# Batch 0's gate columns folded into the QKV projection, with the normalisation pipeline moved one step earlier and the slot fill split into pieces

A Trainium2 kernel in Tile, reviewed for correctness before it was run.

## The reference

~~~python
import numpy as np
import jax
import jax.numpy as jnp
def _softmax(x, axis=-1):
    return jax.nn.softmax(x, axis=axis)
def _gelu(x):
    return jax.nn.gelu(x, approximate=True)
def _silu(x):
    return jax.nn.silu(x)
def _sigmoid(x):
    return jax.nn.sigmoid(x)
def _layernorm(x, axis=-1, eps=1e-05):
    m = jnp.mean(x, axis=axis, keepdims=True)
    v = jnp.var(x, axis=axis, keepdims=True)
    return (x - m) / jnp.sqrt(v + eps)
def _scatter_add(tgt, idx, src, axis=0):
    return tgt.at[idx].add(src)
def _segment_sum(src, seg, n):
    return jax.ops.segment_sum(src, seg, n)
kernel_name = 'mk_prb_d1_jaxref_r4_92c536'
def setup_inputs(seed: int=0):
    np.random.seed(seed)
    _w = jnp.asarray
    def _L0_attn_setup():
        import jax, jax.numpy as jnp
        import numpy as np
        EMBED_DIM = 256
        NUM_HEADS = 16
        HEAD_DIM = EMBED_DIM // NUM_HEADS
        ROPE_BASE = 10000.0
        def rotate_half(x):
            d = x.shape[-1] // 2
            x1, x2 = (x[..., :d], x[..., d:])
            return jnp.concatenate((-x2, x1), axis=-1)
        key = jax.random.key(seed)
        k_x, k_wqkv, k_bqkv, k_wo, k_bo = jax.random.split(key, 5)
        C = EMBED_DIM
        x = jax.random.normal(k_x, (4, 512, C), dtype=jnp.float32)
        s = 1.0 / np.sqrt(C)
        W_qkv = jax.random.uniform(k_wqkv, (C, 3 * C), minval=-s, maxval=s, dtype=jnp.float32)
        b_qkv = jax.random.uniform(k_bqkv, (3 * C,), minval=-s, maxval=s, dtype=jnp.float32)
        W_out = jax.random.uniform(k_wo, (C, C), minval=-s, maxval=s, dtype=jnp.float32)
        b_out = jax.random.uniform(k_bo, (C,), minval=-s, maxval=s, dtype=jnp.float32)
        return {'x': x, 'W_qkv': W_qkv, 'b_qkv': b_qkv, 'W_out': W_out, 'b_out': b_out}
    _L0_attn_in = _L0_attn_setup()
    def _L0_ffn_setup():
        import jax, jax.numpy as jnp
        import numpy as np
        B, S, H = (2, 256, 256)
        E, F = (16, 128)
        G, TOPK_G, TOPK = (4, 2, 4)
        N_SHARED = 2
        ROUTE_SCALE = 1.0
        FS = N_SHARED * F
        def _gate(x, w_gate):
            T = x.shape[0]
            scores = jax.nn.sigmoid(x @ w_gate.T)
            sv = scores.reshape(T, G, E // G)
            group_scores = jax.lax.top_k(sv, 2)[0].sum(-1)
            top_groups = jax.lax.top_k(group_scores, TOPK_G)[1]
            allowed = jnp.zeros((T, G), dtype=bool).at[jnp.arange(T)[:, None], top_groups].set(True)
            masked = jnp.where(allowed[:, :, None], sv, -jnp.inf).reshape(T, E)
            _, idx = jax.lax.top_k(masked, TOPK)
            w = jnp.take_along_axis(scores, idx, axis=1)
            w = w / (w.sum(-1, keepdims=True) + 1e-06) * ROUTE_SCALE
            return (w, idx)
        def _swiglu(x, w1, w3, w2):
            return jax.nn.silu(x @ w1.T) * (x @ w3.T) @ w2.T
        key = jax.random.key(seed)
        ks = jax.random.split(key, 8)
        scale = 0.02
        return {'hidden_states': jax.random.normal(ks[0], (B, S, H), dtype=jnp.float32), 'w_gate': jax.random.normal(ks[1], (E, H), dtype=jnp.float32) * scale, 'w1_e': jax.random.normal(ks[2], (E, F, H), dtype=jnp.float32) * scale, 'w3_e': jax.random.normal(ks[3], (E, F, H), dtype=jnp.float32) * scale, 'w2_e': jax.random.normal(ks[4], (E, H, F), dtype=jnp.float32) * scale, 'w1_s': jax.random.normal(ks[5], (FS, H), dtype=jnp.float32) * scale, 'w3_s': jax.random.normal(ks[6], (FS, H), dtype=jnp.float32) * scale, 'w2_s': jax.random.normal(ks[7], (H, FS), dtype=jnp.float32) * scale}
    _L0_ffn_in = _L0_ffn_setup()
    _d = {'L0_attn_x': _L0_attn_in['x'], 'L0_attn_W_qkv': _L0_attn_in['W_qkv'], 'L0_attn_b_qkv': _L0_attn_in['b_qkv'], 'L0_attn_W_out': _L0_attn_in['W_out'], 'L0_attn_b_out': _L0_attn_in['b_out'], 'L0_ffn_w_gate': _L0_ffn_in['w_gate'], 'L0_ffn_w1_e': _L0_ffn_in['w1_e'], 'L0_ffn_w3_e': _L0_ffn_in['w3_e'], 'L0_ffn_w2_e': _L0_ffn_in['w2_e'], 'L0_ffn_w1_s': _L0_ffn_in['w1_s'], 'L0_ffn_w3_s': _L0_ffn_in['w3_s'], 'L0_ffn_w2_s': _L0_ffn_in['w2_s']}
    _x0 = _d['L0_attn_x']
    _d['L0_attn_x'] = jax.random.normal(jax.random.fold_in(jax.random.key(seed), 1), (4, 1024, 256), dtype=_x0.dtype)
    del _x0
    return _d
def reference(L0_attn_x, L0_attn_W_qkv, L0_attn_b_qkv, L0_attn_W_out, L0_attn_b_out, L0_ffn_w_gate, L0_ffn_w1_e, L0_ffn_w3_e, L0_ffn_w2_e, L0_ffn_w1_s, L0_ffn_w3_s, L0_ffn_w2_s):
    def _L0_attn_ref(x, W_qkv, b_qkv, W_out, b_out):
        import jax, jax.numpy as jnp
        import numpy as np
        EMBED_DIM = 256
        NUM_HEADS = 16
        HEAD_DIM = EMBED_DIM // NUM_HEADS
        ROPE_BASE = 10000.0
        def rotate_half(x):
            d = x.shape[-1] // 2
            x1, x2 = (x[..., :d], x[..., d:])
            return jnp.concatenate((-x2, x1), axis=-1)
        B, T, C = x.shape
        H, Dh = (NUM_HEADS, HEAD_DIM)
        qkv = (x @ W_qkv + b_qkv).reshape(B, T, 3, H, Dh).transpose(2, 0, 3, 1, 4)
        q, k, v = (qkv[0], qkv[1], qkv[2])
        inv_freq = 1.0 / ROPE_BASE ** (jnp.arange(0, Dh, 2, dtype=jnp.float32) / Dh)
        freqs = jnp.arange(T, dtype=jnp.float32)[:, None] * inv_freq[None, :]
        emb = jnp.concatenate((freqs, freqs), axis=-1)
        cos, sin = (jnp.cos(emb), jnp.sin(emb))
        q = q * cos + rotate_half(q) * sin
        k = k * cos + rotate_half(k) * sin
        scale = 1.0 / np.sqrt(Dh)
        attn = jax.nn.softmax(jnp.einsum('bhqd,bhkd->bhqk', q, k) * scale, axis=-1)
        out = jnp.einsum('bhqk,bhkd->bhqd', attn, v)
        out = out.transpose(0, 2, 1, 3).reshape(B, T, C)
        return out @ W_out + b_out
    def _L0_ffn_ref(hidden_states, w_gate, w1_e, w3_e, w2_e, w1_s, w3_s, w2_s):
        import jax, jax.numpy as jnp
        import numpy as np
        B, S, H = (2, 256, 256)
        E, F = (16, 128)
        G, TOPK_G, TOPK = (4, 2, 4)
        N_SHARED = 2
        ROUTE_SCALE = 1.0
        FS = N_SHARED * F
        def _gate(x, w_gate):
            T = x.shape[0]
            scores = jax.nn.sigmoid(x @ w_gate.T)
            sv = scores.reshape(T, G, E // G)
            group_scores = jax.lax.top_k(sv, 2)[0].sum(-1)
            top_groups = jax.lax.top_k(group_scores, TOPK_G)[1]
            allowed = jnp.zeros((T, G), dtype=bool).at[jnp.arange(T)[:, None], top_groups].set(True)
            masked = jnp.where(allowed[:, :, None], sv, -jnp.inf).reshape(T, E)
            _, idx = jax.lax.top_k(masked, TOPK)
            w = jnp.take_along_axis(scores, idx, axis=1)
            w = w / (w.sum(-1, keepdims=True) + 1e-06) * ROUTE_SCALE
            return (w, idx)
        def _swiglu(x, w1, w3, w2):
            return jax.nn.silu(x @ w1.T) * (x @ w3.T) @ w2.T
        shape = hidden_states.shape
        x = hidden_states.reshape(-1, H)
        weights, idx = _gate(x, w_gate)
        combine = (jax.nn.one_hot(idx, E, dtype=x.dtype) * weights[..., None]).sum(1)
        g = jax.nn.silu(jnp.einsum('th,efh->tef', x, w1_e))
        u = jnp.einsum('th,efh->tef', x, w3_e)
        routed = jnp.einsum('tef,ehf,te->th', g * u, w2_e, combine)
        shared = _swiglu(x, w1_s, w3_s, w2_s)
        return (routed + shared).reshape(shape)
    x = L0_attn_x
    xn = _layernorm(x, axis=-1)
    x = x + _L0_attn_ref(xn, L0_attn_W_qkv, L0_attn_b_qkv, L0_attn_W_out, L0_attn_b_out) + _L0_ffn_ref(xn, L0_ffn_w_gate, L0_ffn_w1_e, L0_ffn_w3_e, L0_ffn_w2_e, L0_ffn_w1_s, L0_ffn_w3_s, L0_ffn_w2_s)
    return x
_drawn_inputs = setup_inputs
def setup_inputs(seed=0):
    import zlib
    import numpy as np
    out = dict(_drawn_inputs(seed))
    spreads = {}
    factors = {'L0_attn_W_qkv': 5.048,
     'L0_ffn_w_gate': 8.0,
     'L0_ffn_w1_e': 8.0,
     'L0_ffn_w3_e': 8.0,
     'L0_ffn_w2_e': 8.0,
     'L0_ffn_w1_s': 3.383,
     'L0_ffn_w3_s': 3.348,
     'L0_ffn_w2_s': 3.351,
     'L0_attn_b_qkv': 3.683,
     'L0_attn_b_out': 7.065}
    for name, (base, spread) in spreads.items():
        noise = np.random.default_rng([zlib.crc32(name.encode()), seed]).standard_normal(out[name].shape)
        drawn = base * np.exp(spread * noise) if base else spread * noise
        out[name] = jnp.asarray(drawn.astype(out[name].dtype))
    for name, factor in factors.items():
        out[name] = (out[name] * factor).astype(out[name].dtype)
    return out
~~~

## The kernel before

This version passed the check below.

Parts that the change does not touch are left out, as marked.

~~~python
from contextlib import ExitStack
import concourse.bass as bass
import concourse.tile as tile
from concourse import mybir
from concourse.masks import make_identity
from concourse._compat import with_exitstack
F32 = mybir.dt.float32
I32 = mybir.dt.int32
AF = mybir.ActivationFunctionType
ALU = mybir.AluOpType
AX = mybir.AxisListType
PSUM = bass.MemoryType.PSUM
P = 128
B, T, C = 4, 1024, 256
H, DH = 16, 16
NC_ = C // P
TT = T // P
NT = B * TT
NG = H // 4
E, F = 16, 128
FS = 256
G, EG = 4, 4
TOPK_G, TOPK = 2, 4
VS = DH + 1
VW = H * VS + 16
HALF = 512
QT = 4
SL = 256
R = SL // P
TILES = NT * P * TOPK // SL + E - 1
SLOTS = TILES * SL
STEPS = B * NG * 2 * TT
PROJECT = 29
ROUTE_FROM = 10
PUT_FROM = 34
TILES_FROM = 99
SHARED = ((10, 36),)
GET_AHEAD = 3
FFN_AHEAD = 3
@with_exitstack
def kernel_body(
    ctx: ExitStack,
    tc: tile.TileContext,
    x: bass.AP,
    w_qkv: bass.AP,
    b_qkv: bass.AP,
    w_out: bass.AP,
# ... lines 48 to 58 left out
):
# ... lines 60 to 62 left out
    keep = ctx.enter_context(tc.tile_pool(name="keep", bufs=1))
    dram = ctx.enter_context(tc.tile_pool(name="dram", bufs=1, space=bass.MemoryType.DRAM))
    banks = ctx.enter_context(tc.tile_pool(name="banks", bufs=8, space=PSUM))
    k = Kit(tc, banks)
    k.ident = keep.tile([P, P], F32, name="ident")
    make_identity(nc, k.ident)
    power = keep.tile([P, QT], F32, name="power")
    nc.gpsimd.memset(power, -0.5)
    k.slot_i = keep.tile([P, NT, TOPK], I32, name="slot_i")
    k.wk = keep.tile([P, NT, TOPK], F32, name="wk")
    k.tile_e = keep.tile([P, TILES], I32, name="tile_e")
    wqkv_sb = keep.tile([P, NC_, 3 * C], F32, name="wqkv_sb")
    bqk_sb = keep.tile([P, 2 * C], F32, name="bqk_sb")
    bv_sb = keep.tile([P, NC_], F32, name="bv_sb")
    wout_sb = keep.tile([P, NC_, C], F32, name="wout_sb")
    cos_sb = keep.tile([P, TT, DH], F32, name="cos_sb")
    sin_sb = keep.tile([P, TT, DH], F32, name="sin_sb")
    wg_sb = keep.tile([P, NC_, E], F32, name="wg_sb")
    k.bo_sb = keep.tile([P, C], F32, name="bo_sb")
    k.w1s_sb = keep.tile([P, NC_, FS], F32, name="w1s_sb")
    k.w3s_sb = keep.tile([P, NC_, FS], F32, name="w3s_sb")
    k.w2s_sb = keep.tile([P, FS // P, C], F32, name="w2s_sb")
    k.xnd = dram.tile([NT * P, C], F32, name="xnd")
    k.xnTd = dram.tile([B, P, NC_, T], F32, name="xnTd")
    k.xs = dram.tile([SLOTS, C], F32, name="xs")
    k.ys = dram.tile([SLOTS, C], F32, name="ys")
    k.acc = dram.tile([NT * P, C], F32, name="acc")
    k.xf, k.outf, k.w1, k.w3, k.w2 = xf, outf, w1, w3, w2
    att = Attention(ctx, k, wqkv_sb, bqk_sb, bv_sb, wout_sb, cos_sb, sin_sb)
    k.xnTp = ctx.enter_context(tc.tile_pool(name="xnTp", bufs=2))
    xnT = {}
    rt = tc.tile_pool(name="rt", bufs=1, side="right")
    rt_pool = rt.__enter__()
    logits = rt_pool.tile([P, NT, E], F32, name="logits", tag="logits")
    ff = ctx.enter_context(tc.tile_pool(name="ff", bufs=2))
    norm = Norm(k, att, ff, keep, logits, power)
    nc.scalar.dma_start(out=wg_sb, in_=w_gate.rearrange("(c p) e -> p c e", p=P))
    wg8 = keep.tile([P, NC_, P // E, E], F32, name="wg8")
    nc.scalar.copy(wg8, wg_sb.unsqueeze(2).to_broadcast([P, NC_, P // E, E]))
    norm.wg8 = wg8.rearrange("p c r e -> p c (r e)")
    nc.scalar.dma_start(out=k.bo_sb, in_=b_out.partition_broadcast(P))
    nc.scalar.dma_start(out=bv_sb, in_=b_qkv[2 * C :].rearrange("(c p) -> p c", p=P))
    norm.load(0)
    norm.load(1)
    k.sp(wqkv_sb, w_qkv.rearrange("(c p) f -> p c f", p=P))
    k.sp(bqk_sb, b_qkv[: 2 * C].partition_broadcast(P))
    k.sp(cos_sb, cos.rearrange("(t p) d -> p t d", p=P))
    k.sp(sin_sb, sin.rearrange("(t p) d -> p t d", p=P))
    for q in range(2, NT // QT):
        norm.load(q)
    att.xnT = xnT = norm.xnT
    norm.first(0)
    norm.first(1)
    norm.turn(0, 0)
    norm.turn(0, 1)
    stats, powers = norm.stats_later()
    for t in range(TT + 2):
        if t in (2, 3):
            norm.turn(1, t - 2)
        if t == 3:
            norm.store(0)
            norm.store(1)
        if t >= 6:
            att.max_round(0, 0, 2 * (t - 6))
        if t >= 2:
            att.turn_unit(0, t - 2)
            for _ in range(7):
                if stats:
                    stats.pop(0)()
        if t < TT:
            att.project_unit(0, t)
    assert not stats
    with tc.issue_after(k.rotary):
        for power_of in powers:
            power_of()
    for qt in range(4):
        att.max_round(0, 0, 2 * qt + 1)
    att.max_off(0, 0, 0)
    def weights():
        nc.scalar.dma_start(out=k.w1s_sb, in_=w1s.rearrange("(c p) f -> p c f", p=P))
        nc.scalar.dma_start(out=k.w3s_sb, in_=w3s.rearrange("(c p) f -> p c f", p=P))
        nc.scalar.dma_start(out=k.w2s_sb, in_=w2s.rearrange("(c p) h -> p c h", p=P))
        k.sp(wout_sb, w_out.rearrange("(c p) f -> p c f", p=P))
    def fill():
        zero = ff.tile([P, R, C], F32, name="zero", tag="y", bufs=3)
        nc.gpsimd.memset(zero, 0.0)
        ins = nc.scalar.dma_start(
            out=k.xs.rearrange("(i p r) c -> p i (r c)", p=P, r=R),
            in_=zero.rearrange("p r c -> p (r c)").unsqueeze(1).to_broadcast([P, TILES, R * C]),
        )
        tc.keep_in_program_order(ins)
    k.at_step = {1: weights, 8: fill}
    beside = Beside(k, xnT, ff)
    routing_tensor = []
    routing = route(k, rt_pool, logits, routing_tensor)
    shared = beside.shared_units()
    n_put = NT * TOPK
    done = {"shared": 0}
    tiles, ex = None, None
    def pieces(step):
        nonlocal tiles
        now = norm.pieces(step) + att.own(step)
        while routing_tensor:
            now.append(routing_tensor.pop(0))
        due = 0
        if SHARED[0][0] <= step:
            due = min(SHARED[0][1], 1 + (step - SHARED[0][0]) * 3 // 7)
        if tiles is not None and not tiles:
            due = min(len(shared), SHARED[0][1] + (step - TILES_FROM - TILES) * 2 // 5)
        while done["shared"] < due:
            now.append(shared[done["shared"]])
            done["shared"] += 1
        if step == TILES_FROM:
            tiles = beside.expert_units(ex.enter_context(ex_pool()))
        if tiles:
            now.append(tiles.pop(0))
            if not tiles:
                done["tiles"] = step
        return now
    def ex_pool():
        return tc.tile_pool(name="ex", bufs=2, side="right")
    def advance():
        nonlocal routing
        if routing is not None and next(routing, "end") == "end":
            routing = None
            rt.__exit__(None, None, None)
    ex = ExitStack()
    now = pieces(0)
    for step in range(STEPS):
        beside.tick()
        norm.moves(step)
        if step in k.at_step:
            with tc.issue_after(k.last_exp):
                k.at_step[step]()
        bits = []
        if routing is not None and step >= ROUTE_FROM:
            bits += [advance] * (1 if step >= PUT_FROM else 2 if k.ranking else 3)
        if step >= PUT_FROM and beside.put_next < n_put:
            assert k.slots_known
            bits[:0] = [beside.put] * 2
        if step > done.get("tiles", STEPS):
            if beside.got == 0:
                ex.close()
                beside.rows = att.rows = ctx.enter_context(
                    tc.tile_pool(name="gp", bufs=4, side="right")
                )
            for _ in range(2 if step < STEPS - 2 * TT else 1):
                bits += [beside.get, beside.add]
        then = pieces(step + 1) if step + 1 < STEPS else []
        att.step(now, bool(then), bits, norm.tail(step))
        now = then
    beside.flush()
    att.last_steps()
class Kit:
    def __init__(self, tc, banks):
        self.tc, self.nc, self.banks = tc, tc.nc, banks
        self.last_sp = self.last_exp = None
        self.ranking = self.slots_known = False
        self.summed = 0
    def pe(self, ins):
        self.tc.keep_in_program_order(ins)
    def bank(self, shape, name):
        return self.banks.tile(shape, F32, name=name, tag="b")
    def sp(self, out, in_):
        ins = self.nc.sync.dma_start(out=out, in_=in_)
        self.tc.keep_in_program_order(ins)
        self.last_sp = ins.ins
    def paced(self, ins):
        self.tc.add_manual_dep(
            ins,
            self.pace.name,
            mybir.DependencyInfo(mybir.DependencyClass.Sync, mybir.DependencyReason.DATA),
            reason="pace",
        )
    def rows(self, dram, t, n):
        return dram[t * P : (t + n) * P, :].rearrange("(t p) c -> p t c", p=P)
class Norm:
    def __init__(self, k, att, ff, keep, logits, power):
        self.k, self.nc, self.att, self.ff = k, k.nc, att, ff
        self.logits, self.power = logits, power
        self.less = keep.tile([P, NT], F32, name="less")
        self.sq = keep.tile([P, NT], F32, name="sq")
        self.x4, self.xnT, self.part, self.lg = {}, {}, {}, {}
        self.mv, self.rstd, self.off = {}, {}, {}
    def load(self, q):
        k, att = self.k, self.att
        if q < 2:
            self.x4[q] = att.one.tile([P, QT, C], F32, name=f"x4_{q}", tag=("oc", "acc")[q])
        elif q < 6:
            of = att.qT if q < 4 else att.kT
            if q % 2 == 0:
                of[1, 0] = att.three.tile(
                    [P, 2, T], F32, name=f"qkT_{q}", tag="qT" if q < 4 else "kT"
                )
            self.x4[q] = of[1, 0][:, q % 2, :].rearrange("p (i c) -> p i c", i=QT)
        else:
            self.x4[q] = self.ff.tile([P, QT, C], F32, name=f"x4_{q}", tag="st")
        k.sp(self.x4[q], k.rows(k.xf, q * QT, QT))
    def stats(self, q):
        nc, ff = self.nc, self.ff
        mv = self.mv[q] = ff.tile([P, QT, 2], F32, name=f"mv_{q}", tag="mv")
        for i in range(QT):
            st = ff.tile([P, nc.vector.BN_STATS_DIM], F32, name=f"st_{q}_{i}", tag="bn", bufs=4)
            nc.vector.bn_stats(out=st, in_=self.x4[q][:, i, :])
            nc.vector.bn_aggr(out=mv[:, i, :], in_=st)
        rstd = self.rstd[q] = ff.tile([P, QT], F32, name=f"rstd_{q}", tag="rstd", bufs=8)
        keep = self.k.tc.keep_in_program_order
        keep(nc.gpsimd.tensor_scalar_add(mv[:, :, 1], mv[:, :, 1], 1e-5))
        keep(nc.gpsimd.tensor_tensor(rstd, mv[:, :, 1], self.power, ALU.pow))
    def stats_later(self):
        nc, ff = self.nc, self.ff
        other = [
            self.att.pes.tile([P, HALF], F32, name=f"other_{i}", tag="es")[:, j * C : (j + 1) * C]
# ... lines 276 to 293 left out
        def power(q):
# ... lines 295 to 297 left out
            rstd = self.rstd[q] = ff.tile([P, QT], F32, name=f"rstd_{q}", tag="rstd", bufs=8)
            nc.gpsimd.tensor_tensor(rstd, sq, self.power, ALU.pow)
            off = self.off[q] = ff.tile([P, QT], F32, name=f"off_{q}", tag="off", bufs=6)
# ... lines 301 to 309 left out
    def first(self, q):
        nc = self.nc
        self.stats(q)
        for i in range(QT):
# ... lines 314 to 316 left out
            )
    def scale(self, q):
        nc = self.nc
        for i in range(QT):
            x = self.x4[q][:, i, :]
            nc.scalar.activation(
                x, x, AF.Identity,
                bias=self.off[q][:, i : i + 1], scale=self.rstd[q][:, i : i + 1],
            )
    def store(self, q):
        k = self.k
        k.sp(k.rows(k.xnd, q * QT, QT), self.x4[q])
    def turn(self, q, pair):
        nc, k = self.nc, self.k
        b, hf = divmod(q, 2)
        if hf == 0 and pair == 0 and b < 2:
            self.xnT[b] = k.xnTp.tile([P, NC_, T], F32, name=f"xnT_{b}", tag="xnT")
        if pair == 0:
            if b < 2:
                self.part[q] = self.xnT[b][:, :, hf * HALF : (hf + 1) * HALF]
            else:
                self.part[q] = self.att.one.tile(
                    [P, NC_, HALF], F32, name=f"xnTq_{q}", tag=("oc", "acc")[hf]
                )
        pt = k.bank([P, NC_, 2, P], f"pt_{q}_{pair}")
        for i in range(2):
            for c in range(NC_):
# ... lines 344 to 348 left out
        nc.scalar.copy(
            self.part[q][:, :, pair * 2 * P : (pair + 1) * 2 * P],
            pt.rearrange("p c i n -> p c (i n)"),
        )
    def gate(self, q):
        nc, k = self.nc, self.k
        ps = k.bank([P, HALF], f"pg_{q}")
        for c in range(NC_):
            k.pe(
                nc.tensor.matmul(
                    ps, lhsT=self.wg8[:, c, :], rhs=self.part[q][:, c, :],
                    start=(c == 0), stop=(c == NC_ - 1),
                )
            )
        lg = self.ff.tile([P, R, C], F32, name=f"lg_{q}", tag="y", bufs=3)
        self.lg[q] = lg.rearrange("p r c -> p (r c)")
        nc.scalar.copy(self.lg[q], ps)
    def logits_of(self, q):
        nc, k = self.nc, self.k
        ps = k.bank([P, QT, P], f"plg_{q}")
        for i in range(QT):
            k.pe(nc.tensor.transpose(ps[:, i, :], self.lg[q][:, i * P : (i + 1) * P], k.ident))
        nc.vector.tensor_copy(self.logits[:, q * QT : (q + 1) * QT, :], ps[:, :, :E])
    def moves(self, step):
        k = self.k
        q = step + 2
        if q < NT // QT:
            with k.tc.issue_after(k.last_exp or k.pace):
                self.scale(q)
        if 2 <= step + 1 < NT // QT:
            self.store(step + 1)
        if 2 <= step < NT // QT:
            b, hf = divmod(step, 2)
            if b > 1:
                k.sp(k.xnTd[b][:, :, hf * HALF : (hf + 1) * HALF], self.part[step])
    def tail(self, step):
        return [lambda: self.gate(step)] if step < NT // QT else []
    def pieces(self, step):
        out = []
        if 2 <= step + 1 < NT // QT:
            out += [lambda: self.turn(step + 1, 0), lambda: self.turn(step + 1, 1)]
        if step and step - 1 < NT // QT:
            out.append(lambda: self.logits_of(step - 1))
        return out
def route(k, one, logits, tensor):
    nc = k.nc
    ns = NT * P // SL
    bt = P // E
    nb = NT // bt
    def tile_(shape, name, tag=None, bufs=None):
        return one.tile(shape, F32, name=name, tag=tag or name, bufs=bufs)
    with k.tc.issue_after(k.rotary):
        before = tile_([P, P], "before")
        nc.gpsimd.memset(before, 1.0)
        nc.gpsimd.affine_select(
            out=before, in_=before, compare_op=ALU.is_gt, fill=0.0, base=0,
            pattern=[[1, P]], channel_multiplier=-1,
        )
        ones = tile_([P, P], "ones")
        nc.gpsimd.memset(ones, 1.0)
        step_i = one.tile([P, ns], I32, name="step_i")
        nc.gpsimd.iota(step_i, pattern=[[SL, ns]], base=0, channel_multiplier=0)
        steps = tile_([P, ns], "steps")
        nc.gpsimd.tensor_copy(steps, step_i)
        tile_i = one.tile([P, TILES], I32, name="tile_i")
        nc.gpsimd.iota(tile_i, pattern=[[1, TILES]], base=0, channel_multiplier=0)
        tile_f = tile_([P, TILES], "tile_f")
        nc.gpsimd.tensor_copy(tile_f, tile_i)
        rank_g = tile_([P, NT, G], "rank_g")
# ... lines 418 to 422 left out
    nc.vector.tensor_reduce(
        out=same, in_=k.ident.rearrange("p (t e) -> p e t", e=E), axis=AX.X, op=ALU.add
    )
    shift = NT - bt
    late = tile_([P, NT + shift, E], "late")
    nc.gpsimd.tensor_copy(late, same.unsqueeze(1).to_broadcast([P, NT + shift, E]))
    nc.gpsimd.affine_select(
        out=late, in_=late, compare_op=ALU.is_gt, fill=0.0, base=-E * shift,
        pattern=[[E, NT + shift], [0, E]], channel_multiplier=-1,
    )
    sc = tile_([P, NT, E], "sc")
    k.tc.keep_in_program_order(nc.scalar.activation(sc, logits, AF.Sigmoid))
    yield
    n = NT * G
# ... lines 437 to 451 left out
    yield
    def rank(dst, vals, m, tag, eng):
        for d in range(1, m):
            ge = tile_([P, NT, m - d], f"ge_{tag}_{d}", tag="ge", bufs=2)
# ... lines 456 to 594 left out
class Beside:
    def __init__(self, k, xnT, ff):
        self.k, self.nc, self.tc, self.xnT, self.ff = k, k.nc, k.tc, xnT, ff
        self.rows4, self.held, self.later = {}, [], []
# ... lines 599 to 610 left out
    def hidden(self, xT, wa, wb, tag):
# ... lines 612 to 621 left out
        th = self.ff.tile([P, SL], F32, name=f"th_{tag}", tag="th")
        nc.scalar.activation(th, ph[:, 0, :], AF.Tanh, scale=0.5)
        nc.vector.scalar_tensor_tensor(th, th, 1.0, ph[:, 0, :], ALU.add, ALU.mult)
        gu = self.ff.tile([P, SL], F32, name=f"gu_{tag}", tag="gu", bufs=3)
# ... lines 626 to 632 left out
    def shared_block(self, blk):
# ... lines 634 to 636 left out
        def first(c):
            def run():
                if c == 0:
                    st["x"] = self.ff.tile([P, R, C], F32, name=f"xb_{blk}", tag="y", bufs=3)
# ... lines 641 to 673 left out
    def reload(self, b):
        k = self.k
        self.back.add(b)
        self.xnT[b] = k.xnTp.tile([P, NC_, T], F32, name=f"xnTb_{b}", tag="xnT")
        k.sp(self.xnT[b], k.xnTd[b])
    def fetch(self, q):
        k = self.k
        self.rows4[q] = self.ff.tile([P, QT, C], F32, name=f"rows_{q}", tag="st")
# ... lines 682 to 702 left out
    def expert_units(self, ex):
# ... lines 704 to 707 left out
        def load(i):
            with tc.issue_after(k.last_sp):
                xg = ex.tile([P, R, C], F32, name=f"xg_{i}", tag="xg", bufs=3)
# ... lines 711 to 714 left out
                wa = ex.tile([P, NC_, F], F32, name=f"wa_{i}", tag="wa", bufs=3)
                nc.sync.dma_start(out=wa, in_=w1v[:, :, bass.ds(e * F, F)])
                wb = ex.tile([P, NC_, F], F32, name=f"wb_{i}", tag="wb", bufs=3)
                nc.sync.dma_start(out=wb, in_=w3v[:, :, bass.ds(e * F, F)])
                wc = ex.tile([P, C], F32, name=f"wc_{i}", tag="wc", bufs=3)
# ... lines 720 to 722 left out
        def turn(i):
# ... lines 724 to 728 left out
            xTs[i] = ex.tile([P, NC_, SL], F32, name=f"xT_{i}", tag="xT")
            nc.scalar.copy(xTs[i], pt.rearrange("p c r n -> p c (r n)"))
        def outer(i):
# ... lines 732 to 739 left out
            y = self.ff.tile([P, R, C], F32, name=f"y_{i}", tag="y", bufs=3)
# ... lines 741 to 761 left out
    def get(self):
# ... lines 763 to 767 left out
        if kk == 0:
            self.yg = self.rows.tile([P, TOPK, C], F32, name=f"yg_{t}", tag="yg", bufs=3)
            self.sum = self.rows.tile([P, 1, C], F32, name=f"sum_{t}", tag="sum")
            k.sp(self.sum, k.rows(k.acc, t, 1))
        get = nc.gpsimd.indirect_dma_start(
            out=self.yg[:, kk, :],
# ... lines 774 to 776 left out
        )
        k.paced(get.ins)
        self.held.append((t, kk, self.yg, self.sum))
    def add(self):
        k, nc = self.k, self.nc
        if len(self.held) <= GET_AHEAD and self.got < NT * TOPK:
            return
        if not self.held:
            return
        t, kk, yg, sm = self.held.pop(0)
        nc.vector.scalar_tensor_tensor(
            sm[:, 0, :], yg[:, kk, :], k.wk[:, t, kk : kk + 1], sm[:, 0, :], ALU.mult, ALU.add
        )
        if kk == TOPK - 1:
            to = k.acc if t >= NT - TT else k.outf
            def store():
                k.sp(k.rows(to, t, 1), sm)
                k.summed = t + 1
            self.later.append(store)
class Attention:
    def __init__(self, ctx, k, wqkv_sb, bqk_sb, bv_sb, wout_sb, cos_sb, sin_sb):
        tc = k.tc
        nc = self.nc = k.nc
        self.k = k
        self.wqkv_sb, self.bqk_sb, self.bv_sb, self.wout_sb = wqkv_sb, bqk_sb, bv_sb, wout_sb
        self.cos_sb, self.sin_sb = cos_sb, sin_sb
        one = self.one = ctx.enter_context(tc.tile_pool(name="at1", bufs=1))
        self.two = ctx.enter_context(tc.tile_pool(name="at2", bufs=2))
        self.three = ctx.enter_context(tc.tile_pool(name="at3", bufs=3))
        self.pes = ctx.enter_context(tc.tile_pool(name="at_e", bufs=10))
        self.pads = []
        for i in range(2):
            pad = one.tile([P, 2 * H, 32], F32, name=f"pad_{i}")
            nc.gpsimd.memset(pad, 0.0)
            nc.gpsimd.memset(pad[:, H:, DH : DH + 1], 1.0)
            self.pads.append(pad)
        self.mxs = []
        for i in range(3):
            mx = one.tile([P, 4, 4, 32], F32, name=f"mx_{i}")
            nc.gpsimd.memset(mx, 0.0)
            self.mxs.append(
                (mx[:, :, :, DH : DH + 1], one.tile([P, 4, 4, 1], F32, name=f"mx2_{i}"), mx)
            )
        self.mx_at = 0
        self.qT, self.kT, self.vv, self.q2, self.mx_of, self.o_tok = {}, {}, {}, {}, {}, {}
        self.av, self.accs, self.stores = {}, {}, []
        self.groups = [(b, g) for b in range(B) for g in range(NG)]
        self.at = 0
        self.late, self.then = [], []
    def project_unit(self, b, t):
        nc, k = self.nc, self.k
        if t == 0:
            for gp in range(2):
                if (b, gp) in self.qT:
                    continue
                self.qT[b, gp] = self.three.tile([P, 2, T], F32, name=f"qT_{b}_{gp}", tag="qT")
                self.kT[b, gp] = self.three.tile([P, 2, T], F32, name=f"kT_{b}_{gp}", tag="kT")
            self.vv[b] = self.two.tile([P, TT, VW], F32, name=f"vv_{b}", tag="vv")
            ones = self.vv[b][:, :, : H * VS].rearrange("p t (h d) -> p t h d", d=VS)
            nc.gpsimd.memset(ones[:, :, :, DH:], 1.0)
            nc.gpsimd.memset(self.vv[b][:, :, H * VS :], 1.0)
        n0 = t * P
        ps = [k.bank([P, HALF], f"pqk_{b}_{t}"), k.bank([P, C], f"pv_{b}_{t}")]
        for half, w in ((0, HALF), (1, C)):
            for c in range(NC_):
                k.pe(
                    nc.tensor.matmul(
                        ps[half],
                        lhsT=self.xnT[b][:, c, n0 : n0 + P],
                        rhs=self.wqkv_sb[:, c, half * HALF : half * HALF + w],
                        start=(c == 0),
                        stop=(c == NC_ - 1),
                    )
                )
        if b == 0:
            qk, rot = [
                self.pes.tile([P, HALF], F32, name=f"{n}_{b}_{t}", tag="es").rearrange(
                    "p (h d) -> p h d", d=DH
                )
                for n in ("qk", "rot")
            ]
        else:
            qk, rot = [
                self.two.tile([P, 2 * H, DH], F32, name=f"{n}_{b}_{t}", tag=n, bufs=1)
                for n in ("qk", "rot")
            ]
        nc.vector.tensor_tensor(qk.rearrange("p h d -> p (h d)"), ps[0], self.bqk_sb, ALU.add)
        nc.scalar.copy(
            self.vv[b][:, t, : H * VS].rearrange("p (h d) -> p h d", d=VS)[:, :, :DH],
            ps[1].rearrange("p (h d) -> p h d", d=DH),
        )
        hd = DH // 2
        eng = nc.vector if b == 0 and t % 2 == 0 else nc.gpsimd
        pad = self.pads[t % 2]
        for d0, s0 in ((0, hd), (hd, 0)):
            eng.tensor_tensor(
                rot[:, :, d0 : d0 + hd],
                qk[:, :, s0 : s0 + hd],
                self.sin_sb[:, t, d0 : d0 + hd].unsqueeze(1).to_broadcast([P, 2 * H, hd]),
                ALU.mult,
            )
        eng.tensor_tensor(
            qk, qk, self.cos_sb[:, t, :].unsqueeze(1).to_broadcast([P, 2 * H, DH]), ALU.mult
        )
        k.rotary = eng.tensor_tensor(pad[:, :, :DH], qk, rot, ALU.add).ins
    def fold(self):
        nc, k = self.nc, self.k
        ps = k.bank([P, C], "pbv")
        same = self.two.tile([P, NC_, P], F32, name="bv_same", tag="rot", bufs=1)
        nc.gpsimd.tensor_copy(same, self.bv_sb.unsqueeze(2).to_broadcast([P, NC_, P]))
        for c in range(NC_):
            k.pe(
# ... lines 889 to 892 left out
            )
        nc.vector.tensor_tensor(k.bo_sb, k.bo_sb, ps, ALU.add)
    def turn_unit(self, b, t):
        nc, k = self.nc, self.k
        pad = self.pads[t % 2]
        ks = slice(t * P, (t + 1) * P)
        for dst, g0 in ((self.qT, 0), (self.kT, NG)):
            pt = k.bank([P, NG, P], f"ptr_{b}_{t}_{g0}")
            for g in range(NG):
                h = 4 * (g0 + g)
                k.pe(
                    nc.tensor.transpose(
                        pt[:, g, :], pad[:, h : h + 4, :].rearrange("p h d -> p (h d)"), k.ident
                    )
                )
            for gp in range(2):
                nc.scalar.copy(dst[b, gp][:, :, ks], pt[:, 2 * gp : 2 * gp + 2, :])
    def max_one(self, b, g, s, j):
        nc, k = self.nc, self.k
        qt, hf = divmod(s, 2)
        if (b, g, qt // 4) not in self.mx_of:
            self.mx_of[b, g, qt // 4] = self.mxs[self.mx_at % 3]
            self.mx_at += 1
        ps = k.bank([P, HALF], f"pm_{b}_{g}_{s}_{j}")
        rows = slice(32 * j, 32 * j + 32)
        k.pe(
            nc.tensor.matmul(
                ps,
                lhsT=self.qT[b, g // 2][rows, g % 2, qt * P : (qt + 1) * P],
                rhs=self.kT[b, g // 2][rows, g % 2, hf * HALF : (hf + 1) * HALF],
                start=True,
                stop=True,
            )
        )
        k.pace = nc.vector.tensor_reduce(
            out=self.mx_of[b, g, qt // 4][hf][:, qt % 4, j, :],
            in_=ps,
            axis=AX.X,
            op=ALU.max,
        ).ins
    def max_off(self, b, g, qh):
        nc, k = self.nc, self.k
        first, second, mx = self.mx_of[b, g, qh]
        nc.vector.tensor_tensor(first, first, second, ALU.max)
        ps = k.bank([P, HALF], f"pmt_{b}_{g}_{qh}")
        for i in range(4):
            k.pe(
# ... lines 940 to 943 left out
        self.q2[b, g, qh] = self.three.tile([P, HALF], F32, name=f"q2_{b}_{g}_{qh}", tag="q2")
# ... lines 945 to 950 left out
    def exp_one(self, b, g, s, j):
# ... lines 952 to 964 left out
        e = self.pes.tile([P, HALF], F32, name=f"es_{b}_{g}_{s}_{j}", tag="es")
        k.last_exp = nc.scalar.activation(e, ps, AF.Exp, scale=DH**-0.5).ins
        return e
    def av_part(self, half):
# ... lines 969 to 990 left out
        if kc == TT - 1:
            oT = self.one.tile([P, HALF], F32, name=f"oT_{b}_{g}_{qh}", tag="oT")
            nc.scalar.copy(oT, av)
            self.then.append(lambda: self.normalise(b, g, qh, oT))
    def normalise(self, b, g, qh, oT):
        nc, k = self.nc, self.k
        if (b, qh) not in self.o_tok:
            self.o_tok[b, qh] = self.one.tile([P, 4, C], F32, name=f"ot_{b}_{qh}", tag=f"ot{qh}")
# ... lines 999 to 1005 left out
        rd = self.two.tile([P, 4, 4], F32, name=f"rd_{b}_{g}_{qh}", tag="rd")
        nc.vector.reciprocal(rd, ps[:, :, :, DH])
        nc.vector.tensor_tensor(
            self.o_tok[b, qh][:, :, g * 64 : (g + 1) * 64].rearrange("p i (j d) -> p i j d", j=4),
            ps[:, :, :, :DH],
            rd.unsqueeze(3).to_broadcast([P, 4, 4, DH]),
            ALU.mult,
        )
    def fetch_acc(self, b, qh):
        k = self.k
        t1 = b * TT + qh * 4 + 4
        assert b + 1 < B or k.summed >= t1
        if b + 1 < B or qh == 0:
            self.accs[b, qh] = self.one.tile([P, 4, C], F32, name=f"acc_{b}_{qh}", tag="acc")
        else:
            self.accs[b, qh] = self.rows.tile([P, 4, C], F32, name=f"acc_{b}_{qh}", bufs=1)
        k.sp(self.accs[b, qh], k.rows(k.acc, b * TT + qh * 4, 4))
    def finish(self, b, qh):
        nc, k = self.nc, self.k
        oc = self.one.tile([P, NC_, 4, P], F32, name=f"oc_{b}_{qh}", tag="oc")
        def turn():
            for c in range(NC_):
                pt = k.bank([P, 4, P], f"pf_{b}_{qh}_{c}")
                for i in range(4):
                    k.pe(
# ... lines 1031 to 1034 left out
                nc.scalar.copy(oc[:, c], pt)
        def product():
            acc = self.accs[b, qh]
            for pr in range(2):
                py = k.bank([P, 2, C], f"py_{b}_{qh}_{pr}")
                for i in range(2):
                    for c in range(NC_):
# ... lines 1042 to 1049 left out
                        )
                part = acc[:, 2 * pr : 2 * pr + 2, :]
                nc.vector.tensor_tensor(part, part, py, ALU.add)
            to = k.outf if b == B - 1 else k.acc
            self.stores.append(lambda: k.sp(k.rows(to, b * TT + qh * 4, 4), acc))
        return turn, product
    def max_round(self, b, g, s):
        for j in range(4):
            self.max_one(b, g, s, j)
    def projects(self, at):
        b, r = divmod(at + B * NG * 2 * TT - PROJECT, NG * 2 * TT)
        b -= B - 1
        return (b, r // 2) if b < B and b > 0 and r < 2 * TT and r % 2 == 0 else None
    def own(self, at):
        n, s = divmod(at, 2 * TT)
        b, g = self.groups[n]
        out = []
        if n == 0 and s < 7:
            for r in ((0,), (1,), (2,), (3,), (4,), (5, 6), (7,))[s]:
                out.append(lambda r=r: self.max_round(b, g, TT + r))
        if at == 9:
            out.append(self.fold)
        if s == (7 if n == 0 else 2):
            out.append(lambda: self.max_off(b, g, 1))
        if s == 10 and n + 1 < len(self.groups):
            out.append(lambda: self.max_off(*self.groups[n + 1], 0))
        if s % 8 == 3 and at > 3:
            out.append(lambda: self.then.pop(0)())
        if self.projects(at):
            out.append(lambda: self.project_unit(*self.projects(at)))
        if self.projects(at - 3):
            out.append(lambda: self.turn_unit(*self.projects(at - 3)))
        if g == 0 and b > 0 and s == 5:
            self.parts = self.finish(b - 1, 1)
            out.append(self.parts[0])
        last = 13 if b + 1 < B else 14
        if g == NG - 1 and s == last:
            self.parts = self.finish(b, 0)
            out.append(self.parts[0])
        if g == 0 and b > 0 and s == 6 or g == NG - 1 and s == last + 1:
            out.append(self.parts[1])
        return out
    def step(self, units, more, bits, tail):
        k = self.k
        n, s = divmod(self.at, 2 * TT)
        self.at += 1
        b, g = self.groups[n]
        nxt = self.groups[n + 1] if n + 1 < len(self.groups) else None
        while self.stores:
            self.stores.pop(0)()
        bits, n_bits, hooks = list(bits), len(bits), 0
        def hook(ins):
            nonlocal hooks
            k.pace = ins
            hooks += 1
            with k.tc.issue_after(ins):
                while bits and 4 * (n_bits - len(bits)) < n_bits * hooks:
                    bits.pop(0)()
        def between():
            for unit in units:
                unit()
            if self.late and self.late[0][4]:
                self.av_part(1)
        es = [None] * 4
        for first in range(2):
            for j in range(4):
# ... lines 1116 to 1119 left out
                elif j % 2 == first:
                    es[j] = self.exp_one(b, g, s, j)
                else:
                    self.max_one(*nxt, s, j)
                    hook(k.pace)
            if first == 0:
                between()
        if self.late:
            whole = more or nxt is None or self.late[0][2] % TT == 0
            self.av_part(2 if whole else 0)
        self.late.append([b, g, s, es, 0])
        for unit in tail:
            unit()
        if g == NG - 1:
            if s == (7 if b + 1 < B else 12):
                self.fetch_acc(b, 0)
            if s == 15 and b + 1 < B:
                self.fetch_acc(b, 1)
    def last_steps(self):
        b = B - 1
        self.fetch_acc(b, 1)
        while self.late:
            self.av_part(1 if self.late[0][4] else 2)
        while self.stores:
            self.stores.pop(0)()
        while self.then:
            self.then.pop(0)()
        for turn_or_product in self.finish(b, 1):
            turn_or_product()
        while self.stores:
            self.stores.pop(0)()
def _rope_tables():
    import numpy as np
    d = np.arange(0, DH, 2, dtype=np.float32) / np.float32(DH)
    inv = (np.float32(1.0) / np.power(np.float32(10000.0), d)).astype(np.float32)
    f = np.arange(T, dtype=np.float32)[:, None] * inv[None, :]
    c, s = np.cos(f), np.sin(f)
    return (
        np.concatenate([c, c], axis=1).astype(np.float32),
        np.concatenate([-s, s], axis=1).astype(np.float32),
    )
def kernel(**inputs):
# ... lines 1162 to 1164 left out
    def a(name):
        return np.asarray(inputs["L0_" + name])
    cos, sin = _rope_tables()
    given = {
        "x": a("attn_x"),
        "w_qkv": a("attn_W_qkv"),
        "b_qkv": a("attn_b_qkv"),
        "w_out": a("attn_W_out"),
# ... lines 1173 to 1185 left out
    for name, v in given.items():
        v = np.ascontiguousarray(v)
        arrays[f"in_{name}_dram"] = v
        args.append(
            nc.dram_tensor(
# ... lines 1191 to 1193 left out
    args.append(nc.dram_tensor("out_0_dram", (B, T, C), F32, kind="ExternalOutput").ap())
# ... lines 1195 to 1199 left out
~~~

## The change

The gate weights are placed behind the QKV weights in one SBUF tile, so that batch 0's projection produces the 16 gate columns in the same matmul as V and the first two separate gate passes can go. The other quarters are scaled, turned and gated one step earlier, which lets routing, scatter and expert tiles start one step sooner. The projection is split into `product` and `rotate` so that matmuls are issued ahead of the rotary work. The zero fill of `xs` becomes eight smaller DMAs spread over the steps.

~~~diff
--- before.py
+++ after.py
@@ -30,13 +30,14 @@
 TILES = NT * P * TOPK // SL + E - 1
 SLOTS = TILES * SL
 STEPS = B * NG * 2 * TT
 PROJECT = 29
-ROUTE_FROM = 10
-PUT_FROM = 34
-TILES_FROM = 99
+ROUTE_FROM = 9
+PUT_FROM = 33
+TILES_FROM = 98
 SHARED = ((10, 36),)
 GET_AHEAD = 3
+FILL_FROM, FILLS = 9, 8
 FFN_AHEAD = 3
 @with_exitstack
 def kernel_body(
     ctx: ExitStack,
@@ -70,15 +71,14 @@
     nc.gpsimd.memset(power, -0.5)
     k.slot_i = keep.tile([P, NT, TOPK], I32, name="slot_i")
     k.wk = keep.tile([P, NT, TOPK], F32, name="wk")
     k.tile_e = keep.tile([P, TILES], I32, name="tile_e")
-    wqkv_sb = keep.tile([P, NC_, 3 * C], F32, name="wqkv_sb")
+    wqkv_sb = keep.tile([P, NC_, 3 * C + E], F32, name="wqkv_sb")
     bqk_sb = keep.tile([P, 2 * C], F32, name="bqk_sb")
     bv_sb = keep.tile([P, NC_], F32, name="bv_sb")
     wout_sb = keep.tile([P, NC_, C], F32, name="wout_sb")
     cos_sb = keep.tile([P, TT, DH], F32, name="cos_sb")
     sin_sb = keep.tile([P, TT, DH], F32, name="sin_sb")
-    wg_sb = keep.tile([P, NC_, E], F32, name="wg_sb")
     k.bo_sb = keep.tile([P, C], F32, name="bo_sb")
     k.w1s_sb = keep.tile([P, NC_, FS], F32, name="w1s_sb")
     k.w3s_sb = keep.tile([P, NC_, FS], F32, name="w3s_sb")
     k.w2s_sb = keep.tile([P, FS // P, C], F32, name="w2s_sb")
@@ -95,17 +95,19 @@
     rt_pool = rt.__enter__()
     logits = rt_pool.tile([P, NT, E], F32, name="logits", tag="logits")
     ff = ctx.enter_context(tc.tile_pool(name="ff", bufs=2))
     norm = Norm(k, att, ff, keep, logits, power)
+    att.logits = logits
+    wg_sb = wqkv_sb[:, :, 3 * C :]
     nc.scalar.dma_start(out=wg_sb, in_=w_gate.rearrange("(c p) e -> p c e", p=P))
     wg8 = keep.tile([P, NC_, P // E, E], F32, name="wg8")
     nc.scalar.copy(wg8, wg_sb.unsqueeze(2).to_broadcast([P, NC_, P // E, E]))
     norm.wg8 = wg8.rearrange("p c r e -> p c (r e)")
     nc.scalar.dma_start(out=k.bo_sb, in_=b_out.partition_broadcast(P))
     nc.scalar.dma_start(out=bv_sb, in_=b_qkv[2 * C :].rearrange("(c p) -> p c", p=P))
     norm.load(0)
     norm.load(1)
-    k.sp(wqkv_sb, w_qkv.rearrange("(c p) f -> p c f", p=P))
+    k.sp(wqkv_sb[:, :, : 3 * C], w_qkv.rearrange("(c p) f -> p c f", p=P))
     k.sp(bqk_sb, b_qkv[: 2 * C].partition_broadcast(P))
     k.sp(cos_sb, cos.rearrange("(t p) d -> p t d", p=P))
     k.sp(sin_sb, sin.rearrange("(t p) d -> p t d", p=P))
     for q in range(2, NT // QT):
@@ -121,38 +123,47 @@
             norm.turn(1, t - 2)
         if t == 3:
             norm.store(0)
             norm.store(1)
+        if t < TT:
+            att.product(0, t)
         if t >= 6:
             att.max_round(0, 0, 2 * (t - 6))
         if t >= 2:
             att.turn_unit(0, t - 2)
             for _ in range(7):
                 if stats:
                     stats.pop(0)()
         if t < TT:
-            att.project_unit(0, t)
+            att.rotate(0, t)
     assert not stats
     with tc.issue_after(k.rotary):
         for power_of in powers:
             power_of()
+    norm.scale(2)
     for qt in range(4):
         att.max_round(0, 0, 2 * qt + 1)
     att.max_off(0, 0, 0)
     def weights():
         nc.scalar.dma_start(out=k.w1s_sb, in_=w1s.rearrange("(c p) f -> p c f", p=P))
         nc.scalar.dma_start(out=k.w3s_sb, in_=w3s.rearrange("(c p) f -> p c f", p=P))
         nc.scalar.dma_start(out=k.w2s_sb, in_=w2s.rearrange("(c p) h -> p c h", p=P))
         k.sp(wout_sb, w_out.rearrange("(c p) f -> p c f", p=P))
-    def fill():
-        zero = ff.tile([P, R, C], F32, name="zero", tag="y", bufs=3)
-        nc.gpsimd.memset(zero, 0.0)
+    def fill(n):
+        if n == 0:
+            k.zero = ff.tile([P, QT, C], F32, name="zero", tag="st")
+            nc.gpsimd.memset(k.zero, 0.0)
+        i0, i1 = n * TILES // FILLS, (n + 1) * TILES // FILLS
         ins = nc.scalar.dma_start(
-            out=k.xs.rearrange("(i p r) c -> p i (r c)", p=P, r=R),
-            in_=zero.rearrange("p r c -> p (r c)").unsqueeze(1).to_broadcast([P, TILES, R * C]),
+            out=k.xs[i0 * SL : i1 * SL, :].rearrange("(i p r) c -> p i (r c)", p=P, r=R),
+            in_=k.zero[:, :R, :].rearrange("p r c -> p (r c)").unsqueeze(1).to_broadcast(
+                [P, i1 - i0, R * C]
+            ),
         )
         tc.keep_in_program_order(ins)
-    k.at_step = {1: weights, 8: fill}
+    k.at_step = {1: weights}
+    for n in range(FILLS):
+        k.at_step[FILL_FROM + 2 * n] = lambda n=n: fill(n)
     beside = Beside(k, xnT, ff)
     routing_tensor = []
     routing = route(k, rt_pool, logits, routing_tensor)
     shared = beside.shared_units()
@@ -160,9 +171,9 @@
     done = {"shared": 0}
     tiles, ex = None, None
     def pieces(step):
         nonlocal tiles
-        now = norm.pieces(step) + att.own(step)
+        now = norm.pieces(step, att.own(step))
         while routing_tensor:
             now.append(routing_tensor.pop(0))
         due = 0
         if SHARED[0][0] <= step:
@@ -208,9 +219,9 @@
                 )
             for _ in range(2 if step < STEPS - 2 * TT else 1):
                 bits += [beside.get, beside.add]
         then = pieces(step + 1) if step + 1 < STEPS else []
-        att.step(now, bool(then), bits, norm.tail(step))
+        att.step(now, bool(then), bits)
         now = then
     beside.flush()
     att.last_steps()
 class Kit:
@@ -370,27 +381,28 @@
             k.pe(nc.tensor.transpose(ps[:, i, :], self.lg[q][:, i * P : (i + 1) * P], k.ident))
         nc.vector.tensor_copy(self.logits[:, q * QT : (q + 1) * QT, :], ps[:, :, :E])
     def moves(self, step):
         k = self.k
-        q = step + 2
+        q = step + 3
         if q < NT // QT:
             with k.tc.issue_after(k.last_exp or k.pace):
                 self.scale(q)
+        if step + 2 < NT // QT:
+            self.store(step + 2)
+        if 4 <= step + 1 < NT // QT:
+            b, hf = divmod(step + 1, 2)
+            k.sp(k.xnTd[b][:, :, hf * HALF : (hf + 1) * HALF], self.part[step + 1])
+    def pieces(self, step, own):
+        out = []
+        if step + 2 < NT // QT:
+            out += [lambda: self.turn(step + 2, 0), lambda: self.turn(step + 2, 1)]
+        if 2 <= step < NT // QT:
+            out.append(lambda: self.logits_of(step))
+        if own:
+            out.append(own.pop(0))
         if 2 <= step + 1 < NT // QT:
-            self.store(step + 1)
-        if 2 <= step < NT // QT:
-            b, hf = divmod(step, 2)
-            if b > 1:
-                k.sp(k.xnTd[b][:, :, hf * HALF : (hf + 1) * HALF], self.part[step])
-    def tail(self, step):
-        return [lambda: self.gate(step)] if step < NT // QT else []
-    def pieces(self, step):
-        out = []
-        if 2 <= step + 1 < NT // QT:
-            out += [lambda: self.turn(step + 1, 0), lambda: self.turn(step + 1, 1)]
-        if step and step - 1 < NT // QT:
-            out.append(lambda: self.logits_of(step - 1))
-        return out
+            out.append(lambda: self.gate(step + 1))
+        return out + own
 def route(k, one, logits, tensor):
     nc = k.nc
     ns = NT * P // SL
     bt = P // E
@@ -823,8 +835,11 @@
         self.groups = [(b, g) for b in range(B) for g in range(NG)]
         self.at = 0
         self.late, self.then = [], []
     def project_unit(self, b, t):
+        self.product(b, t)
+        self.rotate(b, t)
+    def product(self, b, t):
         nc, k = self.nc, self.k
         if t == 0:
             for gp in range(2):
                 if (b, gp) in self.qT:
@@ -835,14 +850,14 @@
             ones = self.vv[b][:, :, : H * VS].rearrange("p t (h d) -> p t h d", d=VS)
             nc.gpsimd.memset(ones[:, :, :, DH:], 1.0)
             nc.gpsimd.memset(self.vv[b][:, :, H * VS :], 1.0)
         n0 = t * P
-        ps = [k.bank([P, HALF], f"pqk_{b}_{t}"), k.bank([P, C], f"pv_{b}_{t}")]
-        for half, w in ((0, HALF), (1, C)):
+        ps = [k.bank([P, HALF], f"pqk_{b}_{t}"), k.bank([P, C + E], f"pv_{b}_{t}")]
+        for half, w in ((0, HALF), (1, C if b else C + E)):
             for c in range(NC_):
                 k.pe(
                     nc.tensor.matmul(
-                        ps[half],
+                        ps[half][:, :w],
                         lhsT=self.xnT[b][:, c, n0 : n0 + P],
                         rhs=self.wqkv_sb[:, c, half * HALF : half * HALF + w],
                         start=(c == 0),
                         stop=(c == NC_ - 1),
@@ -862,10 +877,13 @@
             ]
         nc.vector.tensor_tensor(qk.rearrange("p h d -> p (h d)"), ps[0], self.bqk_sb, ALU.add)
         nc.scalar.copy(
             self.vv[b][:, t, : H * VS].rearrange("p (h d) -> p h d", d=VS)[:, :, :DH],
-            ps[1].rearrange("p (h d) -> p h d", d=DH),
-        )
+            ps[1][:, :C].rearrange("p (h d) -> p h d", d=DH),
+        )
+        self.qk = qk, rot
+    def rotate(self, b, t):
+        nc, (qk, rot) = self.nc, self.qk
         hd = DH // 2
         eng = nc.vector if b == 0 and t % 2 == 0 else nc.gpsimd
         pad = self.pads[t % 2]
         for d0, s0 in ((0, hd), (hd, 0)):
@@ -877,9 +895,9 @@
             )
         eng.tensor_tensor(
             qk, qk, self.cos_sb[:, t, :].unsqueeze(1).to_broadcast([P, 2 * H, DH]), ALU.mult
         )
-        k.rotary = eng.tensor_tensor(pad[:, :, :DH], qk, rot, ALU.add).ins
+        self.k.rotary = eng.tensor_tensor(pad[:, :, :DH], qk, rot, ALU.add).ins
     def fold(self):
         nc, k = self.nc, self.k
         ps = k.bank([P, C], "pbv")
         same = self.two.tile([P, NC_, P], F32, name="bv_same", tag="rot", bufs=1)
@@ -1064,9 +1082,9 @@
         n, s = divmod(at, 2 * TT)
         b, g = self.groups[n]
         out = []
         if n == 0 and s < 7:
-            for r in ((0,), (1,), (2,), (3,), (4,), (5, 6), (7,))[s]:
+            for r in (s,) if s < 6 else (6, 7):
                 out.append(lambda r=r: self.max_round(b, g, TT + r))
         if at == 9:
             out.append(self.fold)
         if s == (7 if n == 0 else 2):
@@ -1088,9 +1106,9 @@
             out.append(self.parts[0])
         if g == 0 and b > 0 and s == 6 or g == NG - 1 and s == last + 1:
             out.append(self.parts[1])
         return out
-    def step(self, units, more, bits, tail):
+    def step(self, units, more, bits):
         k = self.k
         n, s = divmod(self.at, 2 * TT)
         self.at += 1
         b, g = self.groups[n]
@@ -1127,10 +1145,8 @@
         if self.late:
             whole = more or nxt is None or self.late[0][2] % TT == 0
             self.av_part(2 if whole else 0)
         self.late.append([b, g, s, es, 0])
-        for unit in tail:
-            unit()
         if g == NG - 1:
             if s == (7 if b + 1 < B else 12):
                 self.fetch_acc(b, 0)
             if s == 15 and b + 1 < B:
~~~

## The check

The check is the build for the chip, then a run in the instruction-level simulator with its race detector on. The run must end, and the outputs must be finite and agree with the reference within bounds. The ways it can end:

A. it passes
B. a data race: two accesses to the same memory (SBUF, PSUM or DRAM) that nothing orders, a PSUM bank conflict among them
C. a semaphore race: a wait that different increments can meet, or an increment or clear that is not ordered with a wait and can change what the wait sees
D. deadlock or hang: instructions wait on each other for ever, whether the build finds the cycle, the simulator stops, or the run times out
E. NaN or inf turns up in an output or on the way
F. wrong values: finite, but they differ from the reference by more than the check allows
G. a read of memory that was never written or still holds another tile's data, or an access out of bounds
H. the build refuses the kernel: no space, an operand or instruction that the hardware rules do not allow, or a check of the builder such as low-precision accumulation
I. the chip stops the program with an error

## The review, before the run

**Router logits (highest risk).** `logits` is `[P, NT, E]` with NT = 32. Before, `tail` ran `gate(step)` for steps 0..7 and `pieces` ran `logits_of(step - 1)`. Together they wrote eight quarters of four tiles, which is all 32.

After the change, `if 2 <= step + 1 < NT // QT` gates only q = 2..7. `if 2 <= step < NT // QT` calls `logits_of` only for q = 2..7. These writes cover tiles 8..31, so tiles 0..7 (batch 0) need another writer.

The intended source is visible. For b = 0 the second matmul is `C + E` = 272 columns wide, and `att.logits = logits` gives Attention the destination. The evacuation, however, copies only `ps[1][:, :C]` into `vv`, and the next line is `self.qk = qk, rot`.

`rotate` does not touch the bank. Nothing shown reads `ps[1][:, C:]`. The omitted Attention lines are unchanged code from before `att.logits` existed, so they cannot use it. The 128 fp32 per partition of `logits[:, 0:8, :]` therefore have no writer.

The reader is `nc.scalar.activation(sc, logits, AF.Sigmoid)` over the whole tile, at step 9. Tile orders it after the writes that exist, but no edge can supply the missing ones. `logits` is the first tile of the first right-side pool, so no earlier tile left data there. The simulator's fill makes those elements NaN, and sigmoid passes NaN into `sc`, then into ranking and the combine weights. The tile as a whole has been written, so this should show as NaN at the sigmoid rather than as a refused stale read. A simulator that names the unwritten read itself would report it as G.

**PSUM.** 272 fp32 is 1088 bytes, within one 2 KiB bank. The Trainium skill's PSUM page limits a matmul output to 512 fp32. Both chunks of the chain use the same `[:, :w]` with start on c = 0, so accumulation is sound. For b > 0 only 256 columns are written and read.

**Weights tile.** `w_gate` goes to columns 768..783 and `w_qkv` to 0..767. The slices are disjoint and both DMAs precede the matmuls. `wg8` still serves q = 2..7. SBUF use is unchanged: 128 bytes are added to `wqkv_sb` and 128 removed with the old `wg_sb`.

**Split projection.** In trip t the order is `product(t)`, `turn_unit(t-2)`, `rotate(t)`. `turn_unit` reads `pads[t % 2]` before `rotate` rewrites it, as before. `self.qk` is consumed before the next `product`. Two `es` tiles per trip fit among ten slots.

**Normalisation pipeline.** `scale(2)` follows the `powers` loop. `moves(step)` scales q = step+3, and that q is turned at step+1. `store(step + 2)` follows its scale. `part[q]` is turned at step q-2, for q = 4..7 stored to `xnTd` by `moves(q-1)`, and gated at step q-1; `logits_of(q)` copies its logits out at step q. `part[6]` reuses the `oc` slot at step 4, after `gate(4)` and the step-3 store of `part[4]`.

**Fill.** `n * TILES // FILLS` for n = 0..7 covers 0..79 with no gap. Fills run at steps 9, 11, .., 23, clear of `weights` at step 1, and end before puts at 33. `zero` holds one of two `st` slots from 9 to 23. `x4_6` and `x4_7` are done by step 5, so one slot remains for `rows_0`. An early `rows_1` fetch would wait for fill 7, which needs nothing from that fetch in the code shown.

**Routing counts.** All three starts move by one, so the 24 steps from routing to puts stay. 128 puts at two per step take 33..96, before 98. `max_round` still covers r = 0..7 by step 6, before `max_off` at step 7.

Least trust: the end of `product`, where the gate columns of `ps[1]` are left in PSUM.

Chances: A 0.02, B 0.01, C 0.00, D 0.03, E 0.52, F 0.03, G 0.37, H 0.02, I 0.00.

Forecast: E.

## The result

The version read memory that it had not written, or went out of bounds.

~~~text
RuntimeError: Attempt to read data for sbuf tensor logits_121 (id: 29) accessed memory that's partially uninitialized
~~~

## The repair

A later version passed the same check. Against the failing version:

~~~diff
--- before.py
+++ after.py
@@ -874,18 +874,20 @@
             qk, rot = [
                 self.two.tile([P, 2 * H, DH], F32, name=f"{n}_{b}_{t}", tag=n, bufs=1)
                 for n in ("qk", "rot")
             ]
         nc.vector.tensor_tensor(qk.rearrange("p h d -> p (h d)"), ps[0], self.bqk_sb, ALU.add)
         nc.scalar.copy(
             self.vv[b][:, t, : H * VS].rearrange("p (h d) -> p h d", d=VS)[:, :, :DH],
             ps[1][:, :C].rearrange("p (h d) -> p h d", d=DH),
         )
+        if b == 0:
+            nc.scalar.copy(self.logits[:, t, :], ps[1][:, C:])
         self.qk = qk, rot
     def rotate(self, b, t):
         nc, (qk, rot) = self.nc, self.qk
         hd = DH // 2
         eng = nc.vector if b == 0 and t % 2 == 0 else nc.gpsimd
         pad = self.pads[t % 2]
         for d0, s0 in ((0, hd), (hd, 0)):
             eng.tensor_tensor(
                 rot[:, :, d0 : d0 + hd],
~~~

## Why

The change moves the router logits of batch 0 to a new producer but never copies them out. The reader still takes the whole tile.

`logits` is `[P, NT, E]`, which is 32 × 16 = 512 fp32 per partition. Before the change, `tail` ran `gate(step)` for steps 0 to 7. `pieces` ran `logits_of(step - 1)` for steps 1 to 8. Each call of `logits_of` writes `self.logits[:, q * QT : (q + 1) * QT, :]`, so q = 0..7 covered tiles 0 to 31.

After the change, the guards are `if 2 <= step < NT // QT` for `logits_of(step)` and `if 2 <= step + 1 < NT // QT` for `gate(step + 1)`. Both now give only q = 2..7. They write tiles 8 to 31, or 24 × 16 = 384 fp32 per partition. Tiles 0 to 7, 128 fp32 per partition, lose their writer.

The replacement is half there. For b = 0 the second matmul is `C if b else C + E` columns wide, so the gate columns reach PSUM in columns 256 to 271 of `ps[1]`. The evacuation reads only `ps[1][:, :C]`. `att.logits = logits` is set, but no line uses it.

In the lines printed, the reader is `nc.scalar.activation(sc, logits, AF.Sigmoid)`, over all 32 tiles. Its order after the `logits_of` copies does not help, because no write of tiles 0 to 7 exists to wait for. The simulator stopped on the read itself: "partially uninitialized" fits 384 written and 128 unwritten elements per partition. The message names the tensor but not the instruction. That the sigmoid is the refused read is inferred from the printed code; the message does not say it.

The repair is two lines: `if b == 0:` and `nc.scalar.copy(self.logits[:, t, :], ps[1][:, C:])`. They run for t = 0..7 and write exactly the eight missing tiles.

They cure the fault and do not merely silence the check, because the values and the layout are right. The Trainium skill's page "TensorE: Matmul & The Clock Gate" gives a matmul as `lhsT.T @ rhs`. With `lhsT=self.xnT[b][:, c, n0 : n0 + P]` the output partitions are therefore the tokens of tile t. Columns 768 to 783 of `wqkv_sb` hold `w_gate`, so the result is one row of 16 logits per token. That is the layout `logits_of` gives the other tiles. A memset of the tile would also have passed the uninitialised-read test, but with wrong routing (not run).

The guard `b == 0` matches the matmul: for b > 0 only 256 columns are computed, and columns `C:` of that bank are not written.

The repair changes nothing else. The eight-part `fill`, the earlier starts in `ROUTE_FROM`, `PUT_FROM` and `TILES_FROM`, the `product`/`rotate` split and the shifted `moves` all stand in the version that passed. They have nothing to do with this failure.

## On a chip

Harm on a chip is to be expected: the sigmoid would take whatever bytes lie in `logits[:, 0:8, :]`, so the 1024 tokens of batch 0 would be routed by values unrelated to their gate product. This rests on the code; no chip run is shown, and nothing shown says what those SBUF bytes would hold.

## The review in hindsight

The review named the cause in full: six of eight quarters gated, tiles 0 to 7 without a writer, the gate columns left in `ps[1]`, and the whole-tile sigmoid as reader. The deciding step was to count q over the new guards and then look for any reader of `ps[1][:, C:]`.

It chose another letter, E at 0.52 against G at 0.37. The step that went wrong is "this should show as NaN at the sigmoid rather than as a refused stale read". It assumed that only bytes of an earlier tile are refused, and that never-written bytes pass through as NaN.

The review's own account held the better answer. The first event in its chain is a read of 128 fp32 per partition that nothing wrote, and any NaN in `sc` could come only after that read. It even noted "A simulator that names the unwritten read itself would report it as G", but gave that the smaller chance.

Its findings of safety for the weights tile, the fill pieces, the split projection and the routing counts agree with the later version, which passed with those parts unchanged apart from the copy added to `product`.

## What to carry to other kernels

When a tile's producer is moved or replaced, list the index ranges that the remaining and new writers cover and compare them with the range that the reader takes. When a matmul is widened to carry extra columns, find the line that copies those columns out of PSUM; a widened product without a matching evacuation can leave its destination unwritten. A read over a partly written tile can be refused at the read itself, before any NaN appears downstream.
